# A change to a kernel

A Trainium2 kernel in raw Bass. Each change is traced through the code before it is run; then its result is given, and at the end why.

## The inputs

From the reference program:

~~~python
kernel_name = 'mk_adaln_ffn_d1_seqx_r2_033c92'
~~~

The reference program's inputs, by name, type and shape:

~~~text
x: float32 [32, 128, 2048]
condB_codebook: float32 [32]
L0_cond_weight: float32 [2048, 2048]
L0_cond_scale_log: float32 [2048, 16, 1]
L0_cond_lora_A: float32 [64, 2048]
L0_cond_lora_B: float32 [2048, 64]
L0_ffn_W_base: float32 [2048, 2048]
L0_ffn_b_base: float32 [2048]
L0_ffn_A_w: float32 [16, 2048]
L0_ffn_B_w: float32 [2048, 16]
L0_ffn_router_w: float32 [8, 2048]
L0_ffn_cores: float32 [8, 16, 16]
~~~

## The kernel

This version passes the check below.

~~~python
import numpy as np
from contextlib import ExitStack
import concourse.bass as bass
import concourse.mybir as mybir
F32 = mybir.dt.float32
F32R = mybir.dt.float32r
I32 = mybir.dt.int32
U8 = mybir.dt.uint8
ALU = mybir.AluOpType
ACT = mybir.ActivationFunctionType
AXX = mybir.AxisListType.X
D = 2048
H = D // 2
NB = 16
NQ = 2 * NB
NT = 32
NE = 8
NR = 16
XW = NE + NR
DX = D + XW
NC = 32
NJ = NC - 1
NP = 6
NV = NJ - NP
SPARE_AT = (0, 3, 9, 13, 17, 21)
CUT = (0, 384, 768, 1152, 1664, DX)
NCH = 5
GROW = float(2.0 ** 100)
FULL = 255.0
GROUP = (2, 3, 4, 4, 3)
NG = len(GROUP)
FIRST = tuple(sum(GROUP[:g]) for g in range(NG + 1))
GC_BEFORE = tuple(NCH * sum(n - 1 for n in GROUP[1:max(g, 1)]) for g in range(NG))
LAST = NG - 1
N0 = GROUP[0]
NMAX = max(GROUP)
LOOK0, LOOK = 1, 2
RAW = 2 * NMAX + 3
HIGH = 2 * NMAX
NM = 3
NS = NB * NCH
RING = 6
AHEAD = 3
ACT_CHUNKS, DVE_CHUNKS = (0, 2), (1, 3, 4)
PER_SLOT = tuple(len(range(p, NT, 3)) for p in range(3))
PER_RING = tuple(len(range(r, NS, RING)) for r in range(RING))
HOME = (2, 2, 0, 0, 1, 1)
RELEASED = (NS - 4, NS - 2, NS)
COMPUTE = (
    "es", "bk", "pd", "dl", "wg", "n", "neg", "mk", "mp", "ac", "tm", "pp", "cl", "ws", "we", "wh", "wl",
    "row", "g0", "hi", "lo", "used", "gc", "gh", "gl", "xh", "xl", "mc", "ea", "ed",
    "bw0", "bshi", "bs", "cr0", "s1", "s0", "m4", "mf", "m5", "e4", "ef", "e5",
    "mx", "nm", "ex", "sm", "rc", "pr", "z", "pz", "zt", "pm", "mh", "ml",
)
LOADS = (
    "sl", "lb", "cb", "id", "la0", "la1", *(f"w{r}" for r in range(RAW)), "r0", "r1", "r2",
    *(f"k{r}" for r in range(RING)), "x0", "x1", "x2", "pi0", "pi1", "pi2", "po0", "po1", "po2", "os0", "os1", "os2",
    "bw", "bb", "cr",
)
def group_of(b):
    return next(g for g in range(NG) if FIRST[g] <= b < FIRST[g + 1])
def units(q):
    for j in range(NV):
        yield ("unit", q, j)
        if j == 8 and q not in (2 * b for b in FIRST):
            yield ("split", q - 1)
    yield ("effect", q)
def startup():
    for q in range(2 * N0 + LOOK0):
        for j in range(NV):
            yield ("unit", q, j)
            if j == 7 and 0 < q <= 2 * N0:
                yield ("rows", q - 1)
            if j == 4 and 3 <= q <= 2 * N0 and q % 2:
                yield ("rows_out", (q - 3) // 2)
            if j == 12 and q == 2 * N0:
                yield ("x_first", 0)
        yield ("effect", q)
    yield ("rows_out", N0 - 1)
def weights_of(g, ahead):
    late = [ev for ev in ahead if ev[0] == "split"]
    ahead = [ev for ev in ahead if ev[0] != "split"]
    done = 0
    for s in range(NS):
        yield ("slot", g, s)
        if s % NB == NB - 1:
            yield ("chunk_out", g, s // NB)
        if s == NS - 10:
            yield ("x_first", g)
        goal = max(done, min(len(ahead), len(ahead) * (s + 1) // (NS - 6)))
        yield from ahead[done:goal]
        done = goal
    yield from late
def tokens_of(g, rest):
    done = 0
    for t in range(NT):
        for c in range(NCH):
            yield ("chunk", g, t, c)
            goal = max(done, min(len(rest), len(rest) * (NCH * t + c + 1) // (NT * NCH - 10)))
            yield from rest[done:goal]
            done = goal
    yield ("split", 2 * FIRST[g + 2] - 1)
    yield ("close", g)
def last_tokens():
    for t in range(-1, NT):
        yield ("step", t)
        if t + 1 < NT:
            yield ("route", t + 1)
        if t < 0:
            yield ("turn", 0)
            yield ("mix", 0)
            continue
        for c in range(NCH - 1):
            yield ("last", t, c)
            if c == 1 and t + 1 < NT:
                yield ("turn", t + 1)
            if c == 2 and t + 1 < NT:
                yield ("mix", t + 1)
        yield ("rest", t)
def walk():
    yield from startup()
    ready = 2 * N0 + LOOK0
    for g in range(NG):
        if g:
            ready = 2 * FIRST[g + 1] + (LOOK if g < LAST else 0)
            yield from weights_of(g, [ev for q in range(2 * FIRST[g + 1], ready) for ev in units(q)])
        if g < LAST:
            yield from tokens_of(g, [ev for q in range(ready, 2 * FIRST[g + 2]) for ev in units(q)])
    yield from last_tokens()
class Room:
    def __init__(self, nc, ctx):
        self.nc = nc
        self.top = -(-nc.sbuf_base // 32) * 32
        raw = [self.space(H * 4) for _ in range(RAW)]
        self.wr = [self.put(f"wr{r}", at, H) for r, at in enumerate(raw)]
        self.wl = [self.put(f"wl{r}", at, H, F32R) for r, at in enumerate(raw)]
        self.wh = [self.take(f"wh{r}", H, F32R) for r in range(HIGH)]
        self.gh = [self.take(f"gh{k}", DX, F32R) for k in range(NMAX)]
        self.gl = [self.take(f"gl{k}", DX, F32R) for k in range(NMAX)]
        at_x = [self.space(NMAX * 512) for _ in range(3)]
        self.xw = [self.put(f"xw{p}", at, NMAX * 128) for p, at in enumerate(at_x)]
        self.xl = [self.put(f"xl{p}", at, NMAX * 128, F32R) for p, at in enumerate(at_x)]
        self.xh = [self.take(f"xh{p}", NMAX * 128, F32R) for p in range(3)]
        at_p = [self.space(DX * 4) for _ in range(3)]
        self.part = [self.put(f"part{p}", at, DX) for p, at in enumerate(at_p)]
        self.rows = [self.put(f"rows{p}", at, DX) for p, at in enumerate(at_p)]
        at_k = [at_p[HOME[r]] + (r % 2) * 4096 for r in range(RING)]
        self.kw = [self.put(f"kw{r}", at, 512) for r, at in enumerate(at_k)]
        self.kl = [self.put(f"kl{r}", at, 512, F32R) for r, at in enumerate(at_k)]
        self.kh = [self.put(f"kh{r}", at + 2048, 512, F32R) for r, at in enumerate(at_k)]
        at_dl = self.top
        self.dl = [self.take(f"dl{k}", H) for k in range(2)]
        at_pp = self.top
        self.pp = self.take("pp", H)
        self.tm = self.take("tm", H)
        self.mk = [self.take(f"mk{k}", H, U8) for k in range(NM)]
        self.mp = [self.take(f"mp{k}", H, U8) for k in range(2)]
        at_lb = self.top
        self.lb = self.take("lb", H)
        self.la = [self.take(f"la{k}", 128) for k in range(2)]
        self.sc = self.take("sc", NB * NB)
        self.rs = self.take("rs", NB * NB)
        self.idn = self.take("idn", 128)
        self.cb = self.take("cb", NC)
        self.cn = self.take("cn", NC)
        self.u = self.take("u", NC + 1)
        self.th = self.take("th", NJ)
        self.bj = self.take("bj", NJ)
        self.dj = self.take("dj", NJ)
        self.sm = self.take("sm", 2)
        assert self.top <= nc.sbuf_usable_end
        self.tmp = self.put("tmp", at_x[0], 1536)
        self.bw = self.put("bw", at_dl, D)
        self.bs = self.put("bs", at_pp, D, F32R, 96)
        self.sa = [self.put(f"sa{k}", at_lb + 512 * k, 128, F32R, 96) for k in range(3)]
        self.z = self.put("z", at_lb + 1536, 128)
        self.zt = self.put("zt", at_lb + 2048, 128)
        self.cr = self.put("cr", at_lb + 2560, 96)
        self.ex = self.put("ex", at_lb + 2944, NE)
        self.pe = self.put("pe", at_lb + 2976, NE)
        self.st = self.put("st", at_lb + 3008, 4)
        def bank(name, n=1):
            return ctx.enter_context(nc.psum_tensor(name, [128, n * 512], F32))[:]
        self.acc = bank("acc", 2)
        self.pd = bank("pd")
        self.m = [bank(f"m{c}") for c in range(NCH)]
        self.pz, self.pm, self.p5 = self.acc[:, 0:512], self.acc[:, 512:1024], self.pd
    def put(self, name, at, n, dtype=F32, rows=128):
        return self.nc.alloc_sbuf_tensor_at(name, [rows, n], dtype, offset=at)[:]
    def space(self, size):
        at = self.top
        self.top += -(-size // 32) * 32
        return at
    def take(self, name, n, dtype=F32):
        return self.put(name, self.space(n * (1 if dtype is U8 else 4)), n, dtype)
def grouped(t, a):
    return t.rearrange("p (a i) -> p a i", a=a)
def per_group(t, g0, n):
    return t[:, g0:g0 + n].unsqueeze(2).to_broadcast([128, n, 128])
def width(c):
    return CUT[c + 1] - CUT[c]
def cols(c):
    return slice(CUT[c], CUT[c + 1])
def k_landed(g, s):
    return 16 * ((g - 1) * PER_RING[s % RING] + s // RING + 1)
def slot_round(g, t):
    return 16 * (g * PER_SLOT[t % 3] + t // 3 + 1)
def wait_consumed(e, S, q):
    g = group_of(q // 2)
    if g == 0:
        e.wait_ge(S["row"], NB * (q // 2 + 1))
    else:
        e.wait_ge(S["used"], NS * g)
def wait_evacuated(e, S, g, t, c):
    if g == 0 and c in ACT_CHUNKS:
        e.wait_ge(S["ea"], len(ACT_CHUNKS) * t + ACT_CHUNKS.index(c) + 1)
    elif g == 0:
        e.wait_ge(S["ed"], len(DVE_CHUNKS) * t + DVE_CHUNKS.index(c) + 1)
    else:
        e.wait_ge(S["ed"], len(DVE_CHUNKS) * NT + NCH * NT * (g - 1) + NCH * t + c + 1)
def raw_of(q):
    return q % RAW
def high_of(q):
    return q % HIGH
LOG2E, LN2H, LN2L = 1.4426950408889634, 0.693359375, -2.12194440054690581e-4
EXP = (1.0 / 40320, 1.0 / 5040, 1.0 / 720, 1.0 / 120, 1.0 / 24, 1.0 / 6, 0.5, 1.0, 1.0)
def scale_steps(e, R, S):
    s, kf, r, p2 = R.tmp[:, 0:256], R.tmp[:, 256:512], R.tmp[:, 512:768], R.tmp[:, 768:1024]
    k1, k2 = R.tmp[:, 1024:1280].bitcast(I32), R.tmp[:, 1280:1536].bitcast(I32)
    es = S["es"]
    e.wait_ge(S["sl"], 16)
    yield e.tensor_scalar(s, R.sc, 100.0, -110.0, ALU.min, ALU.max).then_inc(es, 1)
    e.wait_ge(es, 1)
    yield e.tensor_scalar(k2, s, LOG2E, None, ALU.mult).then_inc(es, 1)
    e.wait_ge(es, 2)
    yield e.tensor_copy(kf, k2).then_inc(es, 1)
    e.wait_ge(es, 3)
    yield e.scalar_tensor_tensor(r, kf, -LN2H, s, ALU.mult, ALU.add).then_inc(es, 1)
    e.wait_ge(es, 4)
    yield e.scalar_tensor_tensor(r, kf, -LN2L, r, ALU.mult, ALU.add).then_inc(es, 1)
    e.wait_ge(es, 5)
    yield e.tensor_scalar(p2, r, EXP[0], EXP[1], ALU.mult, ALU.add).then_inc(es, 1)
    for n, c in enumerate(EXP[2:]):
        e.wait_ge(es, 6 + 2 * n)
        yield e.tensor_tensor(p2, p2, r, ALU.mult).then_inc(es, 1)
        e.wait_ge(es, 7 + 2 * n)
        yield e.tensor_scalar(p2, p2, c, None, ALU.add).then_inc(es, 1)
    e.wait_ge(es, 20)
    yield e.tensor_scalar(k1, k2, 1, None, ALU.arith_shift_right).then_inc(es, 1)
    e.wait_ge(es, 21)
    yield e.tensor_tensor(k2, k2, k1, ALU.subtract).then_inc(es, 1)
    for n, k in enumerate((k1, k2)):
        e.wait_ge(es, 22 + 2 * n)
        yield e.tensor_scalar(k, k, 127.0, None, ALU.add).then_inc(es, 1)
        e.wait_ge(es, 23 + 2 * n)
        yield e.tensor_scalar(k, k, 23, None, ALU.logical_shift_left).then_inc(es, 1)
    e.wait_ge(es, 26)
    yield e.tensor_tensor(p2, p2, R.tmp[:, 1024:1280], ALU.mult).then_inc(es, 1)
    e.wait_ge(es, 27)
    yield e.tensor_tensor(R.sc, p2, R.tmp[:, 1280:1536], ALU.mult).then_inc(es, 1)
    e.wait_ge(es, 28)
    yield e.reciprocal(R.rs[:, 0:NB], R.sc[:, 0:NB]).then_inc(es, 1)
    yield e.reciprocal(R.rs[:, NB:], R.sc[:, NB:]).then_inc(es, 1)
SCALE_FIRST, SCALE_READY = 29, 30
def book_steps(e, R, S):
    cb, cn, th, dj, sm, u = R.cb, R.cn, R.th, R.dj, R.sm, R.u
    bk = S["bk"]
    e.wait_ge(S["cb"], 16)
    yield e.tensor_scalar(cn, cb, -1.0, None, ALU.mult).then_inc(bk, 1)
    e.wait_ge(bk, 1)
    yield e.tensor_tensor(cn, cn, cb, ALU.max).then_inc(bk, 1)
    e.wait_ge(bk, 2)
    yield e.tensor_reduce(sm[:, 0:1], cn, AXX, ALU.max).then_inc(bk, 1)
    e.wait_ge(bk, 3)
    yield e.tensor_scalar(sm[:, 0:1], sm[:, 0:1], 1e-8, None, ALU.max).then_inc(bk, 1)
    e.wait_ge(bk, 4)
    yield e.reciprocal(sm[:, 1:2], sm[:, 0:1]).then_inc(bk, 1)
    e.wait_ge(bk, 5)
    yield e.tensor_scalar(cn, cb, sm[:, 1:2], None, ALU.mult).then_inc(bk, 1)
    e.wait_ge(bk, 6)
    yield e.tensor_tensor(th, cn[:, 0:NJ], cn[:, 1:NC], ALU.add).then_inc(bk, 1)
    e.wait_ge(bk, 7)
    yield e.tensor_scalar(th, th, 0.5, None, ALU.mult).then_inc(bk, 1)
    yield e.tensor_tensor(dj, cn[:, 1:NC], cn[:, 0:NJ], ALU.subtract).then_inc(bk, 1)
    e.wait_ge(bk, 9)
    yield e.tensor_scalar(dj, dj, 1.0 / FULL, None, ALU.mult).then_inc(bk, 1)
    yield e.memset(u[:, 0:1], -3e38).then_inc(bk, 1)
    yield e.memset(u[:, NC:NC + 1], 3e38).then_inc(bk, 1)
    for n, g in enumerate((16, 8, 4, 2, 1)):
        m = NC // (2 * g)
        e0, e1 = g, g + 2 * g * (m - 1) + 1
        e.wait_ge(bk, 12 + 2 * n)
        yield e.tensor_tensor(u[:, e0:e1:2 * g], th[:, e0 - 1:e1 - 1:2 * g], u[:, e0 - g:e1 - g:2 * g],
                              ALU.max).then_inc(bk, 1)
        e.wait_ge(bk, 13 + 2 * n)
        yield e.tensor_tensor(u[:, e0:e1:2 * g], u[:, e0:e1:2 * g], u[:, e0 + g:e1 + g:2 * g],
                              ALU.min).then_inc(bk, 1)
    e.wait_ge(bk, 22)
    yield e.tensor_scalar(R.bj, u[:, 1:NC], -GROW, None, ALU.mult).then_inc(bk, 1)
BOOK_READY = 23
def sync_program(e, R, S, io, part, out):
    def raw(q):
        b, h = q // 2, q % 2
        if q >= RAW:
            wait_consumed(e, S, q - RAW)
        e.dma_start(R.wr[raw_of(q)], io["w"][b][:, h * H:(h + 1) * H]).then_inc(S[f"w{raw_of(q)}"], 16)
    def lora(b):
        if b >= 2:
            e.wait_ge(S["pd"], 4 * (b - 1))
        e.dma_start(R.la[b % 2], io["la"][:, b * 128:(b + 1) * 128]).then_inc(S[f"la{b % 2}"], 16)
    def row(r):
        if r >= 3:
            e.wait_ge(S["row"], r - 2)
        e.dma_start(R.rows[r % 3], io["wb"][r % NB]).then_inc(S[f"r{r % 3}"], 16)
    def weight(g, s):
        r, c, t = s % RING, s // NB, s % NB
        if s >= RING:
            e.wait_ge(S["used"], NS * (g - 1) + s - RING + 1)
        else:
            p = HOME[r]
            e.wait_ge(S[f"po{p}"], 16 * g * PER_SLOT[p])
        e.dma_start(R.kw[r][:, 0:width(c)], io["wb"][t][:, cols(c)]).then_inc(S[f"k{r}"], 16)
    def load_x(g, t):
        if t >= 3 and g < LAST:
            e.wait_ge(S["mc"], NCH * (NT * g + t - 2))
        elif t >= 3:
            e.wait_ge(S["mf"], 4 * (t - 2))
        elif g:
            e.wait_ge(S["mc"], NCH * NT * g)
        a, n = FIRST[g] * 128, GROUP[g] * 128
        e.dma_start(R.xw[t % 3][:, 0:n], io["x"][t][:, a:a + n]).then_inc(S[f"x{t % 3}"], 16)
    def load_part(g, t):
        if t < 3:
            e.wait_ge(S["used"], NS * (g - 1) + RELEASED[t])
        elif g < LAST:
            e.wait_ge(S[f"po{t % 3}"], slot_round(g, t - 3))
        else:
            e.wait_ge(S[f"os{t % 3}"], 16 * (t // 3))
        e.dma_start(R.part[t % 3], part[t]).then_inc(S[f"pi{t % 3}"], 16)
    def store_part(g, t):
        for c in range(NCH):
            wait_evacuated(e, S, g, t, c)
        e.dma_start(part[t], R.part[t % 3]).then_inc(S[f"po{t % 3}"], 16)
    def store_out(t):
        e.wait_ge(S["ef"], 4 * t + 4)
        e.wait_ge(S["e5"], t + 1)
        e.dma_start(out[t], R.part[t % 3][:, 0:D]).then_inc(S[f"os{t % 3}"], 16)
    e.dma_start(R.sc, io["sl"]).then_inc(S["sl"], 16)
    e.dma_start(R.lb, io["lb"]).then_inc(S["lb"], 16)
    lora(0)
    e.dma_start(R.cb, io["cb"].partition_broadcast(128)).then_inc(S["cb"], 16)
    raw(0)
    raw(1)
    lora(1)
    e.dma_start(R.idn, io["id"]).then_inc(S["id"], 16)
    for q in range(2, 2 * N0 + 1):
        raw(q)
    for r in range(3):
        row(r)
    for ev in walk():
        what, at = ev[0], ev[1:]
        if what == "unit":
            q, j = at
            if j == 0 and 2 * N0 < q + 1 < NQ:
                raw(q + 1)
            if j == 12 and q % 2 == 0 and 2 <= q < NQ - 2:
                lora(q // 2 + 1)
        elif what == "rows":
            for r in range(8 * at[0] + 3, min(8 * at[0] + 11, NB * N0)):
                row(r)
        elif what == "x_first" and at[0] == 0:
            e.wait_ge(S["es"], SCALE_READY)
            load_x(0, 0)
            load_x(0, 1)
        elif what == "slot":
            g, s = at
            if s + RING < NS:
                weight(g, s + RING)
            if s == NS - 20:
                load_x(g, 0)
                load_x(g, 1)
            if s == NS - 5:
                load_part(g, 0)
            if s == NS - 3:
                load_part(g, 1)
            if s == NS - 1:
                load_part(g, 2)
        elif what == "chunk":
            g, t, c = at
            if c == 0:
                if t + 2 < NT:
                    load_x(g, t + 2)
                if t:
                    store_part(g, t - 1)
                    if g and t + 2 < NT:
                        load_part(g, t + 2)
            if t == NT - 1 and c == 1:
                for s in range(4):
                    weight(g + 1, s)
        elif what == "close":
            store_part(at[0], NT - 1)
            weight(at[0] + 1, 4)
            weight(at[0] + 1, 5)
        elif what == "split" and at[0] == NQ - 1:
            e.wait_ge(S["bw0"], 1)
            for k in (0, 32, 64):
                e.dma_start(R.bw[k:k + NR, :], io["bw"]).then_inc(S["bw"], 16)
            for k in (0, 64):
                e.dma_start(R.bw[k + NR:k + NR + 1, :], io["b"]).then_inc(S["bb"], 16)
            e.wait_ge(S["cr0"], 1)
            for k in (0, 32, 64):
                e.dma_start(R.cr[:, k:k + NR], io["cores"]).then_inc(S["cr"], 16)
        elif what == "step":
            t = at[0]
            if 0 <= t < NT - 2:
                load_x(LAST, t + 2)
            if t >= 1:
                store_out(t - 1)
                if t + 2 < NT:
                    load_part(LAST, t + 2)
    store_out(NT - 1)
    for p in range(3):
        e.wait_ge(S[f"os{p}"], 16 * PER_SLOT[p])
def tensor_program(e, R, S):
    def delta(q, r):
        b, h = q // 2, q % 2
        n = 2 * q + r
        if n == 0:
            e.wait_ge(S["lb"], 16)
        if h == r == 0:
            e.wait_ge(S[f"la{b % 2}"], 16 * (b // 2 + 1))
        if n:
            e.wait_ge(S["dl"], n)
        for k in range(4):
            done = e.matmul(R.pd[:, k * 128:(k + 1) * 128], R.lb[64 * h:64 * h + 64, (4 * r + k) * 128:(4 * r + k + 1) * 128],
                            R.la[b % 2][64 * h:64 * h + 64, :], start=True, stop=True)
        done.then_inc(S["pd"], 1)
    def own(b, c):
        return CUT[c] <= b * 128 < CUT[c + 1]
    def one(bank, b, c):
        o = b * 128 - CUT[c]
        return e.matmul(bank[:, o:o + 128], R.idn, R.idn, start=False, stop=True)
    def rows(q):
        b, h = q // 2, q % 2
        e.wait_ge(S["we"], q + 1)
        for t in range(8 * h, 8 * h + 8):
            r = NB * b + t
            e.wait_ge(S[f"r{r % 3}"], 16 * (r // 3 + 1))
            for c in range(NCH):
                if t == 0 and b:
                    e.wait_ge(S["lo"], NCH * (b - 1) + c + 1)
                done = e.matmul(R.m[c][:, 0:width(c)], R.wr[raw_of(q)][:, (t % 8) * 128:(t % 8 + 1) * 128],
                                R.rows[r % 3][:, cols(c)], start=t == 0, stop=t == NB - 1 and not own(b, c))
            done.then_inc(S["row"], 1)
        if h:
            if b == 0:
                e.wait_ge(S["id"], 16)
            one(R.m[next(c for c in range(NCH) if own(b, c))], b,
                next(c for c in range(NCH) if own(b, c))).then_inc(S["g0"], 1)
    def slot(g, s):
        c, t, n = s // NB, s % NB, GROUP[g]
        if s == 0:
            e.wait_ge(S["wl"], 2 * FIRST[g + 1] - 2 * N0)
        e.wait_ge(S["gl"], NS * (g - 1) + s + 1)
        h, w = t // 8, width(c)
        for i in range(n):
            b, v = FIRST[g] + i, c * n + i
            q = 2 * b + h
            bank = R.m[v % NCH]
            if t == 0:
                if v < NCH:
                    wait_evacuated(e, S, g - 1, NT - 1, v)
                else:
                    e.wait_ge(S["lo"], NCH * FIRST[g] + v - NCH + 1)
            at = slice((t % 8) * 128, (t % 8 + 1) * 128)
            high, low = R.wh[high_of(q)][:, at], R.wl[raw_of(q)][:, at]
            kh, kl = R.kh[s % RING][:, 0:w], R.kl[s % RING][:, 0:w]
            e.matmul(bank[:, 0:w], high, kh, start=t == 0, stop=False)
            e.matmul(bank[:, 0:w], high, kl, start=False, stop=False)
            done = e.matmul(bank[:, 0:w], low, kh, start=False, stop=t == NB - 1 and not own(b, c))
            if t == NB - 1 and own(b, c):
                done = one(bank, b, c)
            if i == n - 1:
                done.then_inc(S["used"], 1)
            elif t == NB - 1:
                done.then_inc(S["gc"], 1)
    def product(g, t, c, stop):
        n, w = GROUP[g], width(c)
        for k in range(n):
            at = slice(k * 128, (k + 1) * 128)
            xh, xl = R.xh[t % 3][:, at], R.xl[t % 3][:, at]
            gh, gl = R.gh[k][:, cols(c)], R.gl[k][:, cols(c)]
            e.matmul(R.m[c][:, 0:w], xh, gh, start=k == 0, stop=False)
            e.matmul(R.m[c][:, 0:w], xh, gl, start=False, stop=False)
            done = e.matmul(R.m[c][:, 0:w], xl, gh, start=False, stop=stop and k == n - 1)
        return done
    def ready(g, t, c):
        if t == 0:
            n = GROUP[g]
            if g == 0:
                e.wait_ge(S["lo"], NCH * (n - 1) + c + 1)
            else:
                e.wait_ge(S["lo"], NCH * FIRST[g] + max(NCH * (n - 1) + c, c * n + n - 1) + 1)
    def chunk(g, t, c):
        if c == 0:
            e.wait_ge(S["xl"], NT * g + t + 1)
        ready(g, t, c)
        if t:
            wait_evacuated(e, S, g, t - 1, c)
        product(g, t, c, True).then_inc(S["mc"], 1)
    def route(t):
        e.wait_ge(S["xl"], NT * LAST + t + 1)
        ready(LAST, t, NCH - 1)
        if t:
            e.wait_ge(S["e4"], t)
        product(LAST, t, NCH - 1, True).then_inc(S["m4"], 1)
    def low(bank, t, c, start):
        c0, c1 = CUT[c], min(CUT[c + 1], D)
        return e.matmul(bank[:, 0:c1 - c0], R.sa[t % 3], R.bs[:, c0:c1], start=start, stop=True)
    def last(t, c):
        ready(LAST, t, c)
        if t:
            e.wait_ge(S["ef"], 4 * (t - 1) + c + 1)
        product(LAST, t, c, False)
        if c == 0:
            e.wait_ge(S["ml"], t + 1)
            if t == 0:
                e.wait_ge(S["bs"], 1)
        low(R.m[c], t, c, False).then_inc(S["mf"], 1)
    def rest(t):
        if t:
            e.wait_ge(S["e5"], t)
        else:
            e.wait_ge(S["dl"], 2 * NQ)
        low(R.p5, t, NCH - 1, True).then_inc(S["m5"], 1)
    def turn(t):
        e.wait_ge(S["z"], t + 1)
        if t:
            e.wait_ge(S["zt"], t)
        else:
            e.wait_ge(S["cl"], NQ)
        e.transpose(R.pz[:, 0:128], R.z, R.idn).then_inc(S["pz"], 1)
    def mix(t):
        e.wait_ge(S["zt"], t + 1)
        if t:
            e.wait_ge(S["ml"], t)
        else:
            e.wait_ge(S["cr"], 48)
        e.matmul(R.pm[0:96, 0:128], R.cr, R.zt, start=True, stop=True).then_inc(S["pm"], 1)
    delta(0, 0)
    delta(0, 1)
    for ev in walk():
        what, at = ev[0], ev[1:]
        if what == "unit":
            q, j = at
            if q + 1 < NQ and j in (3, 6):
                delta(q + 1, (j - 3) // 3)
        elif what == "rows":
            rows(*at)
        elif what == "slot":
            slot(*at)
        elif what == "chunk":
            chunk(*at)
        elif what == "route":
            route(*at)
        elif what == "turn":
            turn(*at)
        elif what == "mix":
            mix(*at)
        elif what == "last":
            last(*at)
        elif what == "rest":
            rest(*at)
def scalar_program(e, R, S):
    def delta(q, r):
        e.wait_ge(S["pd"], 2 * q + r + 1)
        if q >= 2 and r == 0:
            e.wait_ge(S["we"], q - 1)
        e.activation(R.dl[q % 2][:, r * 512:(r + 1) * 512], R.pd, ACT.Copy, scale=0.5).then_inc(S["dl"], 1)
    def unit(q, j):
        k, w = NV * q + j, R.wr[raw_of(q)]
        if j == 0:
            e.wait_ge(S["n"], q + 1)
            if q == 0:
                e.wait_ge(S["bk"], BOOK_READY)
        if k >= NM:
            e.wait_ge(S["ac"], k - NM + 1)
        e.activation(R.mk[k % NM], w, ACT.Identity, bias=R.bj[:, j:j + 1], scale=GROW).then_inc(S["mk"], 1)
        if j == 1:
            if q:
                e.wait_ge(S["cl"], q)
            e.activation(R.acc, w, ACT.Copy, scale=-1.0).then_inc(S["neg"], 1)
        if j in SPARE_AT:
            i = SPARE_AT.index(j)
            k = NP * q + i
            if k >= 2:
                e.wait_ge(S["tm"], k - 1)
            e.activation(R.mp[k % 2], w, ACT.Identity, bias=R.bj[:, NV + i:NV + i + 1], scale=GROW).then_inc(S["mp"], 1)
    def split(q):
        e.wait_ge(S["we"], q + 1)
        if q - HIGH >= 2 * N0:
            wait_consumed(e, S, q - HIGH)
        e.activation(R.wh[high_of(q)], R.wr[raw_of(q)], ACT.Copy).then_inc(S["wh"], 1)
    def weight(g, s):
        r, w = s % RING, width(s // NB)
        e.wait_ge(S[f"k{r}"], k_landed(g, s))
        e.activation(R.kh[r][:, 0:w], R.kw[r][:, 0:w], ACT.Copy).then_inc(S["gh"], 1)
    def rows_out(b):
        e.wait_ge(S["g0"], b + 1)
        for c in range(NCH):
            e.activation(R.gh[b][:, cols(c)], R.m[c][:, 0:width(c)], ACT.Copy).then_inc(S["hi"], 1)
    def chunk_out(g, c):
        n = GROUP[g]
        for i in range(n):
            v = c * n + i
            if i < n - 1:
                e.wait_ge(S["gc"], GC_BEFORE[g] + c * (n - 1) + i + 1)
            else:
                e.wait_ge(S["used"], NS * (g - 1) + NB * (c + 1))
            e.activation(R.gh[i][:, cols(c)], R.m[v % NCH][:, 0:width(c)], ACT.Copy).then_inc(S["hi"], 1)
    def split_x(g, t):
        n = GROUP[g] * 128
        e.wait_ge(S[f"x{t % 3}"], slot_round(g, t))
        e.activation(R.xh[t % 3][:, 0:n], R.xw[t % 3][:, 0:n], ACT.Copy).then_inc(S["xh"], 1)
    def evacuate(t, c):
        if t >= 3 and c == ACT_CHUNKS[0]:
            e.wait_ge(S[f"po{t % 3}"], slot_round(0, t - 3))
        e.wait_ge(S["mc"], NCH * t + c + 1)
        e.activation(R.part[t % 3][:, cols(c)], R.m[c][:, 0:width(c)], ACT.Copy).then_inc(S["ea"], 1)
    def low_weights():
        e.wait_ge(S["bw"], 48)
        e.wait_ge(S["bb"], 32)
        e.wait_ge(S["cl"], NQ)
        e.wait_ge(S["pp"], NP * NQ)
        e.activation(R.bs, R.bw[0:96, :], ACT.Copy).then_inc(S["bshi"], 1)
    def exps(t):
        e.wait_ge(S["nm"], t + 1)
        e.activation(R.ex, R.part[t % 3][:, D + NR:DX], ACT.Exp, bias=R.st[:, 1:2], scale=1.0).then_inc(S["ex"], 1)
    def turn(t):
        e.wait_ge(S["pz"], t + 1)
        if t:
            e.wait_ge(S["pm"], t)
        e.activation(R.zt, R.pz[:, 0:128], ACT.Copy).then_inc(S["zt"], 1)
    def mix(t):
        e.wait_ge(S["pm"], t + 1)
        if t == 0:
            e.wait_ge(S["s0"], 3)
        if t >= 3:
            e.wait_ge(S["m5"], t - 2)
        for k in (0, 32, 64):
            e.activation(R.sa[t % 3][k:k + NR, :], R.pm[k:k + NR, 0:128], ACT.Copy).then_inc(S["mh"], 1)
    delta(0, 0)
    delta(0, 1)
    for ev in walk():
        what, at = ev[0], ev[1:]
        if what == "unit":
            q, j = at
            unit(q, j)
            if q + 1 < NQ and j in (5, 8):
                delta(q + 1, (j - 5) // 3)
        elif what == "rows_out":
            rows_out(*at)
        elif what == "split":
            split(*at)
        elif what == "slot":
            g, s = at
            if s + AHEAD < NS:
                weight(g, s + AHEAD)
            if g == LAST and s == 20:
                low_weights()
        elif what == "chunk_out":
            chunk_out(*at)
        elif what == "x_first":
            split_x(at[0], 0)
            if at[0] == LAST:
                split_x(LAST, 1)
        elif what == "chunk":
            g, t, c = at
            if c == 0 and t + 1 < NT:
                split_x(g, t + 1)
            if g == 0 and (c - 1) in ACT_CHUNKS:
                evacuate(t, c - 1)
            if t == NT - 1 and c == 3:
                weight(g + 1, 0)
                weight(g + 1, 1)
        elif what == "close":
            weight(at[0] + 1, 2)
        elif what == "route":
            exps(*at)
        elif what == "turn":
            turn(*at)
        elif what == "mix":
            mix(*at)
        elif what == "last":
            t, c = at
            if c == 2 and t + 2 < NT:
                split_x(LAST, t + 2)
def vector_program(e, R, S):
    scales, book = scale_steps(e, R, S), book_steps(e, R, S)
    for _ in range(max(SCALE_READY, BOOK_READY)):
        next(scales, None)
        next(book, None)
    def unit(q, j):
        k = NV * q + j
        e.wait_ge(S["mk"], k + 1)
        if j == 0:
            e.wait_ge(S["neg"], q + 1)
        else:
            e.wait_ge(S["ac"], k)
        e.scalar_tensor_tensor(R.acc, R.mk[k % NM], R.dj[:, j:j + 1], R.acc, ALU.mult, ALU.add).then_inc(S["ac"], 1)
        if j == NV - 1:
            e.wait_ge(S["ac"], k + 1)
            e.wait_ge(S["pp"], NP * (q + 1))
            e.scalar_tensor_tensor(R.wr[raw_of(q)], R.acc, R.cn[:, 0:1], R.pp, ALU.add, ALU.add).then_inc(S["cl"], 1)
    def low_part(k, c, bank, count):
        e.wait_ge(S["hi"], count)
        e.tensor_tensor(R.gl[k][:, cols(c)], bank[:, 0:width(c)], R.gh[k][:, cols(c)].bitcast(F32),
                        ALU.subtract).then_inc(S["lo"], 1)
    def evacuate(g, t, c):
        p = R.part[t % 3][:, cols(c)]
        if g == 0 and c in DVE_CHUNKS:
            if t >= 3 and c == DVE_CHUNKS[0]:
                e.wait_ge(S[f"po{t % 3}"], slot_round(0, t - 3))
            e.wait_ge(S["mc"], NCH * t + c + 1)
            e.tensor_copy(p, R.m[c][:, 0:width(c)]).then_inc(S["ed"], 1)
        elif g:
            if c == 0:
                e.wait_ge(S[f"pi{t % 3}"], slot_round(g - 1, t))
            e.wait_ge(S["mc"], NCH * (NT * g + t) + c + 1)
            e.tensor_tensor(p, R.m[c][:, 0:width(c)], p, ALU.add).then_inc(S["ed"], 1)
    def route(t):
        p, st = R.part[t % 3], R.st
        e.wait_ge(S[f"pi{t % 3}"], slot_round(LAST - 1, t))
        e.wait_ge(S["m4"], t + 1)
        e.tensor_tensor(p[:, cols(NCH - 1)], R.m[NCH - 1][:, 0:width(NCH - 1)], p[:, cols(NCH - 1)],
                        ALU.add).then_inc(S["e4"], 1)
        e.wait_ge(S["e4"], t + 1)
        e.tensor_reduce(st[:, 0:1], p[:, D + NR:DX], AXX, ALU.max).then_inc(S["mx"], 1)
        e.wait_ge(S["mx"], t + 1)
        e.tensor_scalar(st[:, 1:2], st[:, 0:1], -1.0, None, ALU.mult).then_inc(S["nm"], 1)
        e.wait_ge(S["ex"], t + 1)
        e.tensor_reduce(st[:, 2:3], R.ex, AXX, ALU.add).then_inc(S["sm"], 1)
        e.wait_ge(S["sm"], t + 1)
        e.reciprocal(st[:, 3:4], st[:, 2:3]).then_inc(S["rc"], 1)
        e.wait_ge(S["rc"], t + 1)
        e.tensor_scalar(R.pe, R.ex, st[:, 3:4], 2.0, ALU.mult, ALU.mult).then_inc(S["pr"], 1)
        e.wait_ge(S["pr"], t + 1)
        if t:
            e.wait_ge(S["pz"], t)
        e.tensor_tensor(R.z.rearrange("p (a r) -> p a r", a=NE), R.pe.unsqueeze(2).to_broadcast([128, NE, NR]),
                        p[:, D:D + NR].unsqueeze(1).to_broadcast([128, NE, NR]), ALU.mult).then_inc(S["z"], 1)
    def mix(t):
        sa = R.sa[t % 3][32:32 + NR, :]
        e.wait_ge(S["mh"], 3 * t + 3)
        e.tensor_tensor(sa, R.pm[32:32 + NR, 0:128], sa.bitcast(F32), ALU.subtract).then_inc(S["ml"], 1)
    def finish(t, c):
        p = R.part[t % 3][:, cols(c)]
        e.wait_ge(S["mf"], 4 * t + c + 1)
        e.tensor_tensor(p, R.m[c][:, 0:width(c)], p, ALU.add).then_inc(S["ef"], 1)
    def rest(t):
        p = R.part[t % 3][:, CUT[NCH - 1]:D]
        e.wait_ge(S["m5"], t + 1)
        e.tensor_tensor(p, R.p5[:, 0:D - CUT[NCH - 1]], p, ALU.add).then_inc(S["e5"], 1)
    for ev in walk():
        what, at = ev[0], ev[1:]
        if what == "unit":
            unit(*at)
        elif what == "rows_out":
            for c in range(NCH):
                low_part(at[0], c, R.m[c], NCH * at[0] + c + 1)
        elif what == "chunk_out":
            g, c = at
            n = GROUP[g]
            for i in range(n):
                low_part(i, c, R.m[(c * n + i) % NCH], NCH * FIRST[g] + c * n + i + 1)
        elif what == "chunk":
            g, t, c = at
            if c:
                evacuate(g, t, c - 1)
            elif t:
                evacuate(g, t - 1, NCH - 1)
        elif what == "close":
            evacuate(at[0], NT - 1, NCH - 1)
        elif what == "split" and at[0] == NQ - 1:
            e.wait_ge(S["we"], NQ)
            e.memset(R.bw, 0.0).then_inc(S["bw0"], 1)
            e.wait_ge(S["pd"], 2 * NQ)
            e.memset(R.cr, 0.0).then_inc(S["cr0"], 1)
        elif what == "slot" and at == (LAST, 20):
            e.wait_ge(S["bshi"], 1)
            e.tensor_tensor(R.bs[64:96, :], R.bw[64:96, :], R.bs[64:96, :].bitcast(F32),
                            ALU.subtract).then_inc(S["bs"], 1)
        elif what == "route":
            route(*at)
        elif what == "mix":
            mix(*at)
        elif what == "last":
            t, c = at
            if c:
                finish(t, c - 1)
        elif what == "rest":
            finish(at[0], NCH - 2)
            rest(*at)
def gpsimd_program(e, R, S):
    def normalise(q):
        w, d = R.wr[raw_of(q)], R.dl[q % 2]
        e.wait_ge(S[f"w{raw_of(q)}"], 16 * (q // RAW + 1))
        for r in range(2):
            part = slice(512 * r, 512 * r + 512)
            e.wait_ge(S["dl"], 2 * q + r + 1)
            e.tensor_tensor(w[:, part], w[:, part], d[:, part], ALU.add).then_inc(S["wg"], 1)
        e.wait_ge(S["wg"], 2 * q + 2)
        e.wait_ge(S["es"], SCALE_FIRST if q < 2 else SCALE_READY)
        e.tensor_tensor(grouped(w, 8), grouped(w, 8), per_group(R.rs, 8 * q, 8), ALU.mult).then_inc(S["n"], 1)
    def spare(q, i):
        k = NP * q + i
        w = R.wr[raw_of(q)]
        e.wait_ge(S["mp"], k + 1)
        if k == 0:
            e.wait_ge(S["bk"], BOOK_READY)
            e.wait_ge(S["n"], 1)
        else:
            e.wait_ge(S["pp"], k)
        e.tensor_scalar(R.tm, R.mp[k % 2], R.dj[:, NV + i:NV + i + 1], 0.0, ALU.mult, ALU.add).then_inc(S["tm"], 1)
        if i == 0 and q:
            e.wait_ge(S["cl"], q)
        e.wait_ge(S["tm"], k + 1)
        e.tensor_tensor(R.pp, R.pp if i else w, R.tm, ALU.add).then_inc(S["pp"], 1)
    def effective(q):
        w = R.wr[raw_of(q)]
        e.wait_ge(S["cl"], q + 1)
        e.tensor_tensor(grouped(w, 8), grouped(w, 8), per_group(R.sc, 8 * q, 8), ALU.mult).then_inc(S["ws"], 1)
        e.wait_ge(S["ws"], q + 1)
        e.tensor_tensor(w, w, R.dl[q % 2], ALU.add).then_inc(S["we"], 1)
    def split(q):
        e.wait_ge(S["wh"], q - 2 * N0 + 1)
        e.tensor_tensor(R.wl[raw_of(q)], R.wr[raw_of(q)], R.wh[high_of(q)].bitcast(F32),
                        ALU.subtract).then_inc(S["wl"], 1)
    def weight(g, s):
        r, w = s % RING, width(s // NB)
        e.wait_ge(S["gh"], NS * (g - 1) + s + 1)
        e.tensor_tensor(R.kl[r][:, 0:w], R.kw[r][:, 0:w], R.kh[r][:, 0:w].bitcast(F32),
                        ALU.subtract).then_inc(S["gl"], 1)
    def split_x(g, t):
        n = GROUP[g] * 128
        e.wait_ge(S["xh"], NT * g + t + 1)
        e.tensor_tensor(R.xl[t % 3][:, 0:n], R.xw[t % 3][:, 0:n], R.xh[t % 3][:, 0:n].bitcast(F32),
                        ALU.subtract).then_inc(S["xl"], 1)
    def clear():
        e.wait_ge(S["pd"], 2 * NQ)
        for k in range(3):
            e.memset(R.sa[k].bitcast(F32), 1.0).then_inc(S["s1"], 1)
        e.wait_ge(S["s1"], 3)
        for k in range(3):
            e.memset(R.sa[k][32:64, :].bitcast(F32), 0.0).then_inc(S["s0"], 1)
            e.wait_ge(S["s0"], k + 1)
    normalise(0)
    for ev in walk():
        what, at = ev[0], ev[1:]
        if what == "unit":
            q, j = at
            if j in SPARE_AT:
                spare(q, SPARE_AT.index(j))
            if j == 9 and q + 1 < NQ:
                normalise(q + 1)
        elif what == "effect":
            effective(*at)
        elif what == "split":
            split(*at)
        elif what == "slot":
            g, s = at
            if s + AHEAD < NS:
                weight(g, s + AHEAD)
            if g == LAST and s == 20:
                clear()
        elif what == "x_first":
            split_x(at[0], 0)
            if at[0] == LAST:
                split_x(LAST, 1)
        elif what == "chunk":
            g, t, c = at
            if c == 0 and t + 1 < NT:
                split_x(g, t + 1)
            if t == NT - 1 and c == 3:
                weight(g + 1, 0)
                weight(g + 1, 1)
        elif what == "close":
            weight(at[0] + 1, 2)
        elif what == "last":
            t, c = at
            if c == 2 and t + 2 < NT:
                split_x(LAST, t + 2)
def build(nc, io, out):
    part = nc.dram_tensor("part", [NT, 128, DX], F32, kind="Internal").ap()
    with ExitStack() as ctx:
        R = Room(nc, ctx)
        S = {name: ctx.enter_context(nc.semaphore(f"s_{name}")) for name in COMPUTE}
        S.update({name: ctx.enter_context(nc.semaphore(f"d_{name}")) for name in LOADS})
        with nc.Block() as block:
            @block.sync
            def _(e):
                sync_program(e, R, S, io, part, out)
            @block.scalar
            def _(e):
                scalar_program(e, R, S)
            @block.vector
            def _(e):
                vector_program(e, R, S)
            @block.gpsimd
            def _(e):
                gpsimd_program(e, R, S)
            @block.tensor
            def _(e):
                tensor_program(e, R, S)
def kernel(x, condB_codebook, L0_cond_weight, L0_cond_scale_log, L0_cond_lora_A, L0_cond_lora_B, L0_ffn_W_base,
           L0_ffn_b_base, L0_ffn_A_w, L0_ffn_B_w, L0_ffn_router_w, L0_ffn_cores):
    import concourse.bacc as bacc
    from concourse.bass_utils import run_bass_kernel_spmd
    def lay(a):
        return np.ascontiguousarray(a)
    x = np.asarray(x)
    wide = np.concatenate([np.asarray(L0_ffn_W_base), np.asarray(L0_ffn_A_w), np.asarray(L0_ffn_router_w)], axis=0)
    la = np.asarray(L0_cond_lora_A)
    arrays = {
        "x": lay(x.reshape(NT, 128, NB, 128).transpose(0, 3, 2, 1).reshape(NT, 128, D)),
        "w": lay(np.asarray(L0_cond_weight).reshape(NB, 128, NB, 128).transpose(2, 1, 0, 3).reshape(NB, 128, D)),
        "sl": lay(np.asarray(L0_cond_scale_log).reshape(NB, 128, NB).transpose(1, 2, 0).reshape(128, NB * NB)),
        "lb": lay(np.asarray(L0_cond_lora_B).reshape(2, 1024, 64).transpose(0, 2, 1).reshape(128, 1024)),
        "la": lay(np.concatenate([la, la], axis=0)),
        "wb": lay(wide.T.reshape(NB, 128, DX)),
        "cores": lay(np.asarray(L0_ffn_cores).reshape(128, NR)),
        "bw": lay(np.asarray(L0_ffn_B_w).T),
        "b": lay(np.asarray(L0_ffn_b_base).reshape(1, D)),
        "cb": lay(np.asarray(condB_codebook)),
        "id": np.eye(128, dtype=np.float32),
    }
    nc = bacc.Bacc("TRN2", target_bir_lowering=False, num_devices=1)
    io = {k: nc.dram_tensor(f"in_{k}", a.shape, F32, kind="ExternalInput").ap() for k, a in arrays.items()}
    out = nc.dram_tensor("out", [NT, 128, D], F32, kind="ExternalOutput").ap()
    build(nc, io, out)
    r = run_bass_kernel_spmd(nc, [{f"in_{k}": a for k, a in arrays.items()}], core_ids=[0])
    return r.results[0]["out"].reshape(32, 128, D)
~~~

## The check

Each version is built for the chip and then run in the instruction-level simulator with its race detector on. The run must end, and the outputs must be finite and agree with the reference within bounds. A version can fail by a data race, a semaphore race, a deadlock, NaN or inf, wrong values, a read of memory that it has not written, or a refusal by the build. The simulator fills memory that was never written with NaN and refuses most reads of bytes that still belong to an earlier tile. The race detector takes semaphore waits and drains, with what follows from them, as order. Queue order serves between TensorE's matmuls and transposes, except in the row-tile case below; on another engine it does not order a compute instruction's write after an earlier compute instruction's read, whatever the distance. It also counts as data races, when nothing orders them, two engines on one PSUM bank and 32-partition quadrant, reads included; two matmuls from different row tiles of one tiling mode into one bank and quadrant; and two Pool instructions in which different Q7 cores both read or both write the same 16 partitions, the cores being counted from each operand's start partition. A wait on an engine's compute instruction covers its earlier compute instructions. Most reads of SBUF or PSUM bytes last written under another tensor's name are refused, padding included.

## Change 1, to the kernel above

~~~diff
--- before.py
+++ after.py
@@ -46,6 +46,9 @@
 PER_RING = tuple(len(range(r, NS, RING)) for r in range(RING))
 HOME = (2, 2, 0, 0, 1, 1)
 RELEASED = (NS - 4, NS - 2, NS)
+DIRECT = 4
+QUADS = NB // 4
+DU_AT = (2, 8, 14, 20)
 COMPUTE = (
     "es", "bk", "pd", "dl", "wg", "n", "neg", "mk", "mp", "ac", "tm", "pp", "cl", "ws", "we", "wh", "wl",
     "row", "g0", "hi", "lo", "used", "gc", "gh", "gl", "xh", "xl", "mc", "ea", "ed",
@@ -53,7 +56,7 @@
     "mx", "nm", "ex", "sm", "rc", "pr", "z", "pz", "zt", "pm", "mh", "ml",
 )
 LOADS = (
-    "sl", "lb", "cb", "id", "la0", "la1", *(f"w{r}" for r in range(RAW)), "r0", "r1", "r2",
+    "sl", "lb", "cb", "id", "la0", "la1", "ds0", "ds1", "dq0", "dq1", *(f"w{r}" for r in range(RAW)), "r0", "r1", "r2",
     *(f"k{r}" for r in range(RING)), "x0", "x1", "x2", "pi0", "pi1", "pi2", "po0", "po1", "po2", "os0", "os1", "os2",
     "bw", "bb", "cr",
 )
@@ -136,7 +139,10 @@
         self.wl = [self.put(f"wl{r}", at, H, F32R) for r, at in enumerate(raw)]
         self.wh = [self.take(f"wh{r}", H, F32R) for r in range(HIGH)]
         self.gh = [self.take(f"gh{k}", DX, F32R) for k in range(NMAX)]
+        at_gh, at_gl = self.top - DX * 4, self.top + (NMAX - 1) * DX * 4
         self.gl = [self.take(f"gl{k}", DX, F32R) for k in range(NMAX)]
+        self.la = [self.put(f"la{k}", at_gh + 2048 * k, 512) for k in range(2)]
+        self.ds = [self.put(f"ds{k}", at_gl + 4096 * k, H) for k in range(2)]
         at_x = [self.space(NMAX * 512) for _ in range(3)]
         self.xw = [self.put(f"xw{p}", at, NMAX * 128) for p, at in enumerate(at_x)]
         self.xl = [self.put(f"xl{p}", at, NMAX * 128, F32R) for p, at in enumerate(at_x)]
@@ -157,7 +163,6 @@
         self.mp = [self.take(f"mp{k}", H, U8) for k in range(2)]
         at_lb = self.top
         self.lb = self.take("lb", H)
-        self.la = [self.take(f"la{k}", 128) for k in range(2)]
         self.sc = self.take("sc", NB * NB)
         self.rs = self.take("rs", NB * NB)
         self.idn = self.take("idn", 128)
@@ -218,6 +223,9 @@
         e.wait_ge(S["ed"], len(DVE_CHUNKS) * t + DVE_CHUNKS.index(c) + 1)
     else:
         e.wait_ge(S["ed"], len(DVE_CHUNKS) * NT + NCH * NT * (g - 1) + NCH * t + c + 1)
+def early(q):
+    first = 16 + len(DU_AT) * (q - 1)
+    return range(first, first + len(DU_AT)) if 0 < q and first < 16 * QUADS else ()
 def raw_of(q):
     return q % RAW
 def high_of(q):
@@ -298,16 +306,28 @@
     e.wait_ge(bk, 22)
     yield e.tensor_scalar(R.bj, u[:, 1:NC], -GROW, None, ALU.mult).then_inc(bk, 1)
 BOOK_READY = 23
-def sync_program(e, R, S, io, part, out):
+def sync_program(e, R, S, io, part, delta, out):
     def raw(q):
         b, h = q // 2, q % 2
         if q >= RAW:
             wait_consumed(e, S, q - RAW)
         e.dma_start(R.wr[raw_of(q)], io["w"][b][:, h * H:(h + 1) * H]).then_inc(S[f"w{raw_of(q)}"], 16)
-    def lora(b):
-        if b >= 2:
-            e.wait_ge(S["pd"], 4 * (b - 1))
-        e.dma_start(R.la[b % 2], io["la"][:, b * 128:(b + 1) * 128]).then_inc(S[f"la{b % 2}"], 16)
+    def lora(Q):
+        if Q >= 2:
+            e.wait_ge(S["pd"], DIRECT + 16 * (Q - 1))
+        e.dma_start(R.la[Q % 2], io["la"][:, Q * 512:(Q + 1) * 512]).then_inc(S[f"la{Q % 2}"], 16)
+    def delta_out(n):
+        Q, ot, p = n // 16, n % 16, n // 2 % 2
+        e.wait_ge(S["dl"], DIRECT + n + 1)
+        e.dma_start(delta[4 * Q:4 * Q + 4, :, (ot - 1) * 128:(ot + 1) * 128].rearrange("b p i -> p b i"),
+                    R.ds[p].rearrange("p (b i) -> p b i", b=4)).then_inc(S[f"ds{p}"], 16)
+    def delta_in(q):
+        b, h = q // 2, q % 2
+        pairs = 8 * (b // 4) + 4 * h + 4
+        for p in range(2):
+            e.wait_ge(S[f"ds{p}"], 16 * (pairs // 2))
+        e.wait_ge(S["we"], q - 1)
+        e.dma_start(R.dl[q % 2], delta[b, :, h * H:(h + 1) * H]).then_inc(S[f"dq{q % 2}"], 16)
     def row(r):
         if r >= 3:
             e.wait_ge(S["row"], r - 2)
@@ -351,20 +371,28 @@
     e.dma_start(R.cb, io["cb"].partition_broadcast(128)).then_inc(S["cb"], 16)
     raw(0)
     raw(1)
-    lora(1)
     e.dma_start(R.idn, io["id"]).then_inc(S["id"], 16)
     for q in range(2, 2 * N0 + 1):
         raw(q)
     for r in range(3):
         row(r)
+    lora(1)
+    for n in range(1, 16, 2):
+        delta_out(n)
     for ev in walk():
         what, at = ev[0], ev[1:]
         if what == "unit":
             q, j = at
             if j == 0 and 2 * N0 < q + 1 < NQ:
                 raw(q + 1)
-            if j == 12 and q % 2 == 0 and 2 <= q < NQ - 2:
-                lora(q // 2 + 1)
+            if j in DU_AT and early(q):
+                n = early(q)[DU_AT.index(j)]
+                if n % 2:
+                    delta_out(n)
+                if n % 16 == 15 and n // 16 + 2 < QUADS:
+                    lora(n // 16 + 2)
+            if j == 5 and 1 <= q < NQ - 1:
+                delta_in(q + 1)
         elif what == "rows":
             for r in range(8 * at[0] + 3, min(8 * at[0] + 11, NB * N0)):
                 row(r)
@@ -422,19 +450,24 @@
     for p in range(3):
         e.wait_ge(S[f"os{p}"], 16 * PER_SLOT[p])
 def tensor_program(e, R, S):
-    def delta(q, r):
-        b, h = q // 2, q % 2
-        n = 2 * q + r
-        if n == 0:
+    def direct(h, r):
+        if h == r == 0:
             e.wait_ge(S["lb"], 16)
-        if h == r == 0:
-            e.wait_ge(S[f"la{b % 2}"], 16 * (b // 2 + 1))
-        if n:
-            e.wait_ge(S["dl"], n)
+            e.wait_ge(S["la0"], 16)
+        else:
+            e.wait_ge(S["dl"], 2 * h + r)
         for k in range(4):
-            done = e.matmul(R.pd[:, k * 128:(k + 1) * 128], R.lb[64 * h:64 * h + 64, (4 * r + k) * 128:(4 * r + k + 1) * 128],
-                            R.la[b % 2][64 * h:64 * h + 64, :], start=True, stop=True)
+            ot = (4 * r + k) * 128
+            done = e.matmul(R.pd[:, k * 128:(k + 1) * 128], R.lb[64 * h:64 * h + 64, ot:ot + 128],
+                            R.la[0][64 * h:64 * h + 64, 0:128], start=True, stop=True)
         done.then_inc(S["pd"], 1)
+    def delta(n):
+        Q, h, ot = n // 16, n % 16 // 8, n % 8 * 128
+        if n % 16 == 0:
+            e.wait_ge(S[f"la{Q % 2}"], 16 * (Q // 2 + 1))
+        e.wait_ge(S["dl"], DIRECT + n)
+        e.matmul(R.pd, R.lb[64 * h:64 * h + 64, ot:ot + 128], R.la[Q % 2][64 * h:64 * h + 64, :],
+                 start=True, stop=True).then_inc(S["pd"], 1)
     def own(b, c):
         return CUT[c] <= b * 128 < CUT[c + 1]
     def one(bank, b, c):
@@ -531,7 +564,7 @@
         if t:
             e.wait_ge(S["e5"], t)
         else:
-            e.wait_ge(S["dl"], 2 * NQ)
+            e.wait_ge(S["dl"], DIRECT + 16 * QUADS)
         low(R.p5, t, NCH - 1, True).then_inc(S["m5"], 1)
     def turn(t):
         e.wait_ge(S["z"], t + 1)
@@ -547,14 +580,16 @@
         else:
             e.wait_ge(S["cr"], 48)
         e.matmul(R.pm[0:96, 0:128], R.cr, R.zt, start=True, stop=True).then_inc(S["pm"], 1)
-    delta(0, 0)
-    delta(0, 1)
+    for n in range(DIRECT):
+        direct(n // 2, n % 2)
+    for n in range(16):
+        delta(n)
     for ev in walk():
         what, at = ev[0], ev[1:]
         if what == "unit":
             q, j = at
-            if q + 1 < NQ and j in (3, 6):
-                delta(q + 1, (j - 3) // 3)
+            if j in DU_AT and early(q):
+                delta(early(q)[DU_AT.index(j)])
         elif what == "rows":
             rows(*at)
         elif what == "slot":
@@ -572,11 +607,16 @@
         elif what == "rest":
             rest(*at)
 def scalar_program(e, R, S):
-    def delta(q, r):
-        e.wait_ge(S["pd"], 2 * q + r + 1)
-        if q >= 2 and r == 0:
-            e.wait_ge(S["we"], q - 1)
-        e.activation(R.dl[q % 2][:, r * 512:(r + 1) * 512], R.pd, ACT.Copy, scale=0.5).then_inc(S["dl"], 1)
+    def direct(h, r):
+        e.wait_ge(S["pd"], 2 * h + r + 1)
+        e.activation(R.dl[h][:, r * 512:(r + 1) * 512], R.pd, ACT.Copy, scale=0.5).then_inc(S["dl"], 1)
+    def delta(n):
+        p, ot = n // 2 % 2, n % 2 * 128
+        e.wait_ge(S["pd"], DIRECT + n + 1)
+        if n >= 4 and n % 2 == 0:
+            e.wait_ge(S[f"ds{p}"], 16 * (n // 4))
+        e.activation(R.ds[p].rearrange("p (b i) -> p b i", b=4)[:, :, ot:ot + 128],
+                     R.pd.rearrange("p (b i) -> p b i", b=4), ACT.Copy, scale=0.5).then_inc(S["dl"], 1)
     def unit(q, j):
         k, w = NV * q + j, R.wr[raw_of(q)]
         if j == 0:
@@ -649,15 +689,17 @@
             e.wait_ge(S["m5"], t - 2)
         for k in (0, 32, 64):
             e.activation(R.sa[t % 3][k:k + NR, :], R.pm[k:k + NR, 0:128], ACT.Copy).then_inc(S["mh"], 1)
-    delta(0, 0)
-    delta(0, 1)
+    for n in range(DIRECT):
+        direct(n // 2, n % 2)
+    for n in range(16):
+        delta(n)
     for ev in walk():
         what, at = ev[0], ev[1:]
         if what == "unit":
             q, j = at
             unit(q, j)
-            if q + 1 < NQ and j in (5, 8):
-                delta(q + 1, (j - 5) // 3)
+            if j in DU_AT and early(q):
+                delta(early(q)[DU_AT.index(j)])
         elif what == "rows_out":
             rows_out(*at)
         elif what == "split":
@@ -784,7 +826,7 @@
         elif what == "split" and at[0] == NQ - 1:
             e.wait_ge(S["we"], NQ)
             e.memset(R.bw, 0.0).then_inc(S["bw0"], 1)
-            e.wait_ge(S["pd"], 2 * NQ)
+            e.wait_ge(S["pd"], DIRECT + 16 * QUADS)
             e.memset(R.cr, 0.0).then_inc(S["cr0"], 1)
         elif what == "slot" and at == (LAST, 20):
             e.wait_ge(S["bshi"], 1)
@@ -807,7 +849,10 @@
         e.wait_ge(S[f"w{raw_of(q)}"], 16 * (q // RAW + 1))
         for r in range(2):
             part = slice(512 * r, 512 * r + 512)
-            e.wait_ge(S["dl"], 2 * q + r + 1)
+            if q < 2:
+                e.wait_ge(S["dl"], 2 * q + r + 1)
+            elif r == 0:
+                e.wait_ge(S[f"dq{q % 2}"], 16 * (q // 2))
             e.tensor_tensor(w[:, part], w[:, part], d[:, part], ALU.add).then_inc(S["wg"], 1)
         e.wait_ge(S["wg"], 2 * q + 2)
         e.wait_ge(S["es"], SCALE_FIRST if q < 2 else SCALE_READY)
@@ -847,7 +892,7 @@
         e.tensor_tensor(R.xl[t % 3][:, 0:n], R.xw[t % 3][:, 0:n], R.xh[t % 3][:, 0:n].bitcast(F32),
                         ALU.subtract).then_inc(S["xl"], 1)
     def clear():
-        e.wait_ge(S["pd"], 2 * NQ)
+        e.wait_ge(S["pd"], DIRECT + 16 * QUADS)
         for k in range(3):
             e.memset(R.sa[k].bitcast(F32), 1.0).then_inc(S["s1"], 1)
         e.wait_ge(S["s1"], 3)
@@ -892,6 +937,7 @@
                 split_x(LAST, t + 2)
 def build(nc, io, out):
     part = nc.dram_tensor("part", [NT, 128, DX], F32, kind="Internal").ap()
+    delta = nc.dram_tensor("delta", [NB, 128, D], F32, kind="Internal").ap()
     with ExitStack() as ctx:
         R = Room(nc, ctx)
         S = {name: ctx.enter_context(nc.semaphore(f"s_{name}")) for name in COMPUTE}
@@ -899,7 +945,7 @@
         with nc.Block() as block:
             @block.sync
             def _(e):
-                sync_program(e, R, S, io, part, out)
+                sync_program(e, R, S, io, part, delta, out)
             @block.scalar
             def _(e):
                 scalar_program(e, R, S)
~~~

### Trace

1. Hunks in order.
   - Constants: `DIRECT = 4`, `QUADS = 4`, `DU_AT = (2, 8, 14, 20)`. New DMA semaphores are ds0, ds1, dq0, dq1.
   - Room: la0/la1 (512 columns each) move onto gh3's bytes. New ds0/ds1 (1024 columns each) sit on gl3's bytes. The old 128-column la pair is removed.
   - `early(q)` maps a unit index to four delta numbers.
   - Sync: `lora(Q)` is per quad, and `delta_out`, `delta_in` are new. The prologue changes, the old `lora` call at j == 12 goes, and calls at `DU_AT` and j == 5 appear.
   - Tensor: `direct` and a 512-column `delta(n)` into pd. `rest` waits on the new dl total.
   - Scalar: `direct` into dl, `delta(n)` into ds.
   - Vector and Pool: pd totals become 68, and `normalise` waits on dq for q >= 2.
   - build: internal DRAM `delta` [16, 128, 2048].

2. Space and placement. DX = 2072, so one gh or gl tile is 8288 bytes, which is 259 × 32 with no padding. `at_gh` is therefore gh3's start. `at_gl` is top + 3 × 8288, which is gl3's start. The la pair takes 4096 bytes and the ds pair 8192, both within 8288. The total shrinks by 1024 bytes, so space raises no refusal.

3. New operands. The matmul moving operand is `R.la[Q % 2][64h:64h+64, :]`, K = 64 and N = 512 fp32. Its output fills pd, exactly one 2 KiB bank. `lb` starts on the same partition, 0 or 64. The activation reads pd as (4, 128) and writes ds at columns `ot:ot+128` of four 256-column groups. The store's SBUF side keeps partitions in dim 0 (`p (b i) -> p b i`), and blocks are stepped on the DRAM side. Shapes are [128, 4, 256] on both sides. These are legal.

4. Prologue, pd bank. `direct(0,0)` waits lb and la0 at 16. The next three wait dl 1, 2, 3, and `delta(0)` waits dl 4. Scalar waits pd 1..4 for the direct parts, then `DIRECT + n + 1`. Does a row tile at 0 overlap one at 64 in pd? Delta 8 waits dl 12, which follows scalar's read of delta 7, so the two row tiles are separated by a semaphore.

5. ds slots. p = n // 2 % 2. Scalar n = 4 waits ds0 16, met by `delta_out(1)`. n = 6 waits ds1 16, met by `delta_out(3)`. n = 8 waits ds0 32, after `delta_out(5)`. Sync's `delta_out(n)` waits dl `DIRECT + n + 1`, both halves written. One store is in flight per semaphore, because scalar refills a slot only after the full count. No early fill of a count is possible.

6. `delta_in(q)`. At q = 2: b = 1, h = 0, pairs = 4, so ds0 and ds1 are each at 32. That covers pairs 0..3, columns 0..1023 of quad 0. At q = 3: pairs = 8, 64 each. The wait `we >= q - 1` covers `effective(q - 2)`, the last reader of dl[q % 2]. `normalise(2)` waits dq0 16, `normalise(3)` dq1 16. For q < 2 the dl waits 1..4 match the direct parts. The DRAM read is ordered behind completed stores.

7. Walk for the first quad after the prologue. `early(1)` = 16..19, `early(2)` = 20..23, `early(4)` = 28..31. Tensor `delta(16)` waits la1 at 16 (Q = 1, 1 // 2 + 1 = 1). The prologue's `lora(1)` meets it. At q = 1, j = 7, `rows(0)` needs we 1, which Pool gives in `effective(0)`. Sync at j = 5 needs the same count, so nothing here forms a cycle.

8. Which calls load la for each quad? The removed block was `lora(q // 2 + 1)` at j == 12. The prologue now calls `lora(0)` and `lora(1)`. In the walk the call is:
   `if n % 16 == 15 and n // 16 + 2 < QUADS: lora(n // 16 + 2)`.
   - n = 15 would give `lora(2)`. But `early` starts at 16, and n = 15 is issued by the prologue loop `for n in range(1, 16, 2): delta_out(n)`, which carries no lora call.
   - n = 31 gives `lora(3)`, waiting pd 4 + 32 = 36.
   - n = 47 gives 4 < 4, false. n = 63 gives 5 < 4, false.
   So Q = 0, 1, 3 are loaded and Q = 2 never is.

9. Could another line raise la0? Its only increment is in `lora(Q)` with Q even, and only Q = 0 is ever called. la0 stops at 16. `early(5)` = 32..35, and tensor at q = 5, j = 2 runs `delta(32)`. There Q = 2 and the line `e.wait_ge(S[f"la{Q % 2}"], 16 * (Q // 2 + 1))` asks la0 >= 32. It is never met.

10. Consequence. Unit 5 lies in `tokens_of(0)`. Tensor stops there. Scalar `delta(32)` waits pd 37, while pd stands at 36. Sync `delta_out(33)` waits dl 38, and dl stands at 36. Pool and Vector then starve on mk and mp. The wait is unconditional, so no schedule escapes it.

11. Later place: gl3 first written. Group 2 has four blocks, so vector `low_part(3, ...)` writes gl3 at `chunk_out(2, 0)`, around units 18 and 19. Have `delta_out(61)` and `delta_out(63)` finished reading ds by then? Scalar n = 60 and n = 62 wait ds at 240, covering pairs through 29. `delta_in` asks 256 only at q = 25. No printed ds wait covers pairs 30 and 31 before the gl3 write. Per the Trainium skill, DMA completion is not FIFO per issuing engine, though a later descriptor's completion on one SDMA engine's queue implies the earlier one has finished reading. It is a possible race, and it lies well after unit 5.

12. gh3 over la. Scalar writes gh3 itself after waiting pd for delta 63, so the matmul reads are finished. That place is ordered.

13. Anything failing before unit 5? dl[0] and dl[1] are first written by `direct`. la and ds are written under their own names before being read, and gh3/gl3 are untouched in groups 0 and 1. `lora(3)` at q = 4 waits pd 36, after delta 31 has read la1. No earlier fault appears.

14. Weighing. The missing `lora(2)` is certain and is met first, at `delta(32)`. The gl3 overlap is only possible and is never reached. The forecast is a deadlock with the tensor queue held on la0 >= 32.

Verdict before the run: it deadlocks (chance of passing: 3 in 100).

### Result

The version deadlocked.

~~~text
DeadlockException: Deadlock detected!
simulate(): machine quiescent with 5 timeline(s) still parked — deadlock:
  Core 0: PE is stuck at I-14102 (EventSemaphore, just before kernel.py:469): d_la0 (Sem158) is 16 and must be >= 32. Everything found on this core that adds to it has run; SP I-161 (DMACopy, kernel.py:318) is the last in program order.
  Core 0: PL is stuck at I-11636 (EventSemaphore, just before kernel.py:869): s_mp (Sem108) is 31 and must be >= 32. ACT I-3001 (Activation, kernel.py:638) would add 1, but comes 3 instructions after I-2996, where ACT is stuck; 160 more instructions would add to it.
  Core 0: SP is stuck at I-288 (DMACopy, kernel.py:351): s_mc (Sem127) is 4 and must be >= 5. PE I-14110 (Matmult, kernel.py:528) would add 1, but comes 7 instructions after I-14102, where PE is stuck; 635 more instructions would add to it.
  Core 0: DVE is stuck at I-6994 (EventSemaphore, just before kernel.py:752): s_mk (Sem107) is 128 and must be >= 129. ACT I-2999 (Activation, kernel.py:628) would add 1, but comes 2 instructions after I-2996, where ACT is stuck; 671 more instructions would add to it.
  Core 0: ACT is stuck at I-2996 (EventSemaphore, just before kernel.py:618): s_pd (Sem102) is 36 and must be >= 37. PE I-14103 (Matmult, kernel.py:469) would add 1, but comes 1 instruction after I-14102, where PE is stuck; 31 more instructions would add to it.
~~~

## Trying a fix

Steps 8 and 9 found it: PE's d_la0 is 16, needs 32, because quad 2 is never loaded. A repair must issue `lora(2)` after delta 15; the prologue's end suits. Step 11's unguarded gl3 write over ds0/ds1 also needs both stores complete, count 256 each.

~~~diff
--- before.py
+++ after.py
@@ -380,4 +380,5 @@
     for n in range(1, 16, 2):
         delta_out(n)
+    lora(2)
     for ev in walk():
         what, at = ev[0], ev[1:]
@@ -756,4 +757,7 @@
             e.scalar_tensor_tensor(R.wr[raw_of(q)], R.acc, R.cn[:, 0:1], R.pp, ALU.add, ALU.add).then_inc(S["cl"], 1)
     def low_part(k, c, bank, count):
+        if k == NMAX - 1:
+            for p in range(2):
+                e.wait_ge(S[f"ds{p}"], 64 * QUADS)
         e.wait_ge(S["hi"], count)
         e.tensor_tensor(R.gl[k][:, cols(c)], bank[:, 0:width(c)], R.gh[k][:, cols(c)].bitcast(F32),
~~~

`lora(2)` waits for pd 20, so delta 15 has read la0, and it raises la0 to the 32 that delta 32 needs. Each ds semaphore gets 16 stores, so 256 is reachable; `delta_out(63)` is issued in unit 12, before group 2 writes gl3. No placement changes. The risk left is a later fault in the new DRAM path; counts for dq, we and dl all match on recount, so a pass is likely. Chance of passing: 88 in 100.

The patched version passed the check.

The run confirms that the missing load was the fault that stopped the program; on a chip the patched version was not run. `lora(2)` cures it and keeps the change. The guard in `low_part` adds more order than needed: "unguarded" and "also needs both stores complete" are false, because later `raw` loads already order the stores' reads before the gl3 write. The code shows no further place to mend.

## Why change 1 failed

A wait for a count can end only if the program holds enough increments. That rule comes from the code and the message. Before the change, the prologue loaded blocks 0 and 1, and the call at j == 12 with even q from 2 to 28 loaded blocks 2 to 15, so each la wait had its load. A chip would hang too, since no instruction adds the missing 16 (not run).

The trace in hindsight. The forecast before the first run was right. Steps 8 and 9 decided it.

Step 10: "Sync `delta_out(33)` waits dl 38" is false as the place where SP stops. SP stops earlier, in `load_x(0, 3)`, which needs `mc` 5 with 4 reached.

Step 11: "It is a possible race" is false. Its ds counts hold, but `raw(14)`, issued in unit 13, follows both stores on the same queue and the same 16 engines. Its full count reaches DVE through `w`, `n` and `mk` before the gl3 write. Within one ring a later write comes after an earlier read, so the stores have finished reading; the Trainium skill states this under "Two DMAs through the same engine are not ordered".

To carry over. When a prefetch call moves under an index condition in a loop whose first indices are handled by a separate prologue, list every index that should trigger it and compare the total increments with each wait on that semaphore.
